# A change to a kernel

A Trainium2 kernel in raw Bass. Each change is traced through the code before it is run; then its result is given, and at the end why.

## The inputs

From the reference program:

~~~python
kernel_name = 'mk_gnn_resnorm_d1_gnn_r32_c59dbb'
_drawn_inputs = setup_inputs
def setup_inputs(seed: int=0):
    np.random.seed(seed)
    _w = jnp.asarray
    def _rec_inputs():
        import jax
        import jax.numpy as jnp
        _gk = jax.random.key(seed)
        x = -0.0003713 + 1 * jax.random.normal(jax.random.fold_in(_gk, 1), (3125, 256), jnp.float32)
        src = jax.random.randint(jax.random.fold_in(_gk, 2), (50000,), 0, 3125, jnp.int32)
        dst = jax.random.randint(jax.random.fold_in(_gk, 3), (50000,), 0, 3125, jnp.int32)
        _o = jnp.argsort(dst, stable=True)
        src = src[_o]
        dst = dst[_o]
        edge_type_8 = jax.random.randint(jax.random.fold_in(_gk, 12), (50000,), 0, 8, jnp.int32)
        return (x, src, dst, edge_type_8)
    x, src, dst, edge_type_8 = _rec_inputs()
    def _L0_gnn_setup():
        import jax, jax.numpy as jnp
        import numpy as np
        N, E = (50000, 25000)
        IN = HID = OUT = 256
        K = 3
        def _gcn_norm(edge_index, num_nodes):
            row, col = (edge_index[0], edge_index[1])
            deg = jax.ops.segment_sum(jnp.ones((edge_index.shape[1],), jnp.float32), col, num_segments=num_nodes)
            dis = jnp.where(deg > 0, jax.lax.rsqrt(jnp.maximum(deg, 1.0)), 0.0)
            return dis[row] * dis[col]
        def _tagconv(x, src, dst, norm, W, b):
            out = x @ W[0]
            h = x
            for k in range(1, K + 1):
                msg = norm[:, None] * h[src]
                h = jax.ops.segment_sum(msg, dst, num_segments=x.shape[0])
                out = out + h @ W[k]
            return out + b
        key = jax.random.key(seed)
        ks = jax.random.split(key, 9)
        s = 0.02
        return {'x': jax.random.normal(ks[0], (N, IN), dtype=jnp.float32), 'edge_index': jax.random.randint(ks[1], (2, E), 0, N, dtype=jnp.int32), 'edge_type': jax.random.randint(ks[2], (E,), 0, 8, dtype=jnp.int32), 'W1': jax.random.normal(ks[3], (K + 1, IN, HID), dtype=jnp.float32) * s, 'b1': jnp.zeros((HID,), dtype=jnp.float32), 'W2': jax.random.normal(ks[4], (K + 1, HID, HID), dtype=jnp.float32) * s, 'b2': jnp.zeros((HID,), dtype=jnp.float32), 'W3': jax.random.normal(ks[5], (K + 1, HID, OUT), dtype=jnp.float32) * s, 'b3': jnp.zeros((OUT,), dtype=jnp.float32)}
    _L0_gnn_all = _L0_gnn_setup()
    _L0_gnn_in = {k: v for k, v in _L0_gnn_all.items() if k in ('W1', 'b1', 'W2', 'b2', 'W3', 'b3')}
    del _L0_gnn_all
    return {'x': x, 'src': src, 'dst': dst, 'edge_type_8': edge_type_8, 'L0_gnn_W1': _L0_gnn_in['W1'], 'L0_gnn_b1': _L0_gnn_in['b1'], 'L0_gnn_W2': _L0_gnn_in['W2'], 'L0_gnn_b2': _L0_gnn_in['b2'], 'L0_gnn_W3': _L0_gnn_in['W3'], 'L0_gnn_b3': _L0_gnn_in['b3']}
def setup_inputs(seed=0):
    import zlib
    import numpy as np
    out = dict(_drawn_inputs(seed))
    spreads = {'L0_gnn_b1': (0.0, 0.544), 'L0_gnn_b2': (0.0, 0.1), 'L0_gnn_b3': (0.0, 0.1)}
    factors = {'L0_gnn_W1': 3.608}
    for name, (base, spread) in spreads.items():
        noise = np.random.default_rng([zlib.crc32(name.encode()), seed]).standard_normal(out[name].shape)
        drawn = base * np.exp(spread * noise) if base else spread * noise
        out[name] = jnp.asarray(drawn.astype(out[name].dtype))
    for name, factor in factors.items():
        out[name] = (out[name] * factor).astype(out[name].dtype)
    return out
~~~

## The kernel

This version passes the check below. Parts that the changes do not touch are left out, as marked.

~~~python
from contextlib import ExitStack
import concourse.bass as bass
from concourse import mybir
P = 128
N = 3125
E = 50000
F = 256
NT = 25
NP = NT * P
TAIL = N - (NT - 1) * P
GW = 11
NG = 285
BG = 95
NQ = 3
KEYS = NT * GW
WIN = 256
GRAN = 16
NR = 8
SB_ = 6
NB = 4
RB = 4
SC = 2048.0
SV = 16.0
EPS = 1e-5
NCH = -(-E // P)
PT = 9
LOW = 2.0 ** -10
HIGH = 60000.0
AMAX = 87.5
NAM = 125
ALU = mybir.AluOpType
ACT = mybir.ActivationFunctionType
AX = mybir.AxisListType
F32 = mybir.dt.float32
F16 = mybir.dt.float16
# ... lines 36 to 38 left out
U8 = mybir.dt.uint8
def rows(t):
    return P if t < NT - 1 else TAIL
def schedule():
    out = [("T", 0, 0), ("T", 0, 1)]
    for t in range(NT):
        if t + 2 < NT:
            out.append(("T", 0, t + 2))
        out.append(("P", 0, 3, t))
    for L in range(3):
        for k in (2, 1, 0):
            for t in range(NT):
                out.append(("P", L, k, t))
                if k == 0 and L < 2:
                    if t >= 1:
                        out.append(("T", L + 1, t - 1))
                    if t >= 2:
                        out.append(("P", L + 1, 3, t - 2))
        if L < 2:
            out.append(("T", L + 1, NT - 1))
            out.append(("P", L + 1, 3, NT - 2))
            out.append(("P", L + 1, 3, NT - 1))
    return out
def general_path(nc, x, edges, Ws, bb, vd, out, A8, bank, cst, dg, w, g, lnb, identf, onesf, S, s_msg):
# ... lines 63 to 65 left out
    def take(n, dt=F32):
        v = region[:, at[0]:at[0] + 4 * n].bitcast(dt)
        at[0] += 4 * n
        return v
# ... lines 70 to 72 left out
    oh = take(PT * P)
# ... lines 74 to 82 left out
    def op(name, fn, inc=1):
        line.append((name, fn, inc))
    def loop(fns, lp):
        line.append(("loop", fns, lp))
    def opened(e):
        e.sem_inc(S["s_ld"], 1)
        e.sem_inc(S["s_turn"], 1)
# ... lines 90 to 100 left out
    DG = bank[7]
# ... lines 102 to 136 left out
    def v_out(t, acc, b):
        op("dve", lambda e: e.tensor_scalar(wt, acc, cst[:, 0, t:t + 1], None, ALU.mult))
        op("sp", lambda e: e.dma_start(vd[b][t * P:(t + 1) * P, :], wt), 16)
# ... lines 140 to 144 left out
    for L in range(3):
# ... lines 146 to 229 left out
            turn += inc
        eng.wait_ge(S["s_turn"], turn)
    return run
def bass_tag_gnn_layernorm(nc, x, table, heads, edges, Ws, bs, vd, out):
    SCHED = schedule()
    pe_no, v_no, t_no = {}, {}, {}
    for it in SCHED:
# ... lines 237 to 242 left out
    vbuf = {(L, k): (L + 3 - k) % 2 for L in range(3) for k in (3, 2, 1)}
    with ExitStack() as ctx:
        def sb(name, shape, dt):
            return ctx.enter_context(nc.sbuf_tensor(name, shape, dt))
        def ps(name, shape, dt):
            return ctx.enter_context(nc.psum_tensor(name, shape, dt))
        def sem(name):
            return ctx.enter_context(nc.semaphore(name))
        A8 = sb("A8", [P, NT, NP], F8)
        V = [sb(f"V{i}", [P, NT, 512], F16) for i in range(2)]
        gT = sb("gT", [P, NT, 2, 2, P], F16)
        Whl = sb("Whl", [P, 3, 2, 4, 512], F16)
        bb = sb("bb", [P, 3, F], F32)
        identf = sb("identf", [P, P], F32)
        iotaB = sb("iotaB", [P, P], F16)
        iotaK = sb("iotaK", [P, KEYS + 1], F16)
        ones16 = sb("ones16", [P, 2], F16)
        thr = sb("thr", [P, 2, NQ], F32)
        cnt = sb("cnt", [P, 4], F32)
        idx = sb("idx", [P, 4], I32)
        dg = sb("dg", [P, 8, NT], F32)
        cst = sb("cst", [P, 5, NT], F32)
        xr = sb("xr", [P, RB, F], F32)
        t1 = sb("t1", [P, RB, F], F32)
        t2 = sb("t2", [P, 2, F], F32)
        w = sb("w", [P, RB, F], F32)
        g = sb("g", [P, RB, F], F32)
        lnb = sb("lnb", [P, RB, 12], F32)
        epst = sb("epst", [P, 2], F32)
        stat = sb("stat", [P, 12 * NT + 3], F32)
        ast = sb("ast", [P, NAM], F32)
        chk = sb("chk", [P, 40], F32)
        want = sb("want", [1, 4], F32)
        flag = sb("flag", [1, 2], I32)
        onesf = sb("onesf", [P, 2], F32)
        Wraw = V[0][:, :, :].rearrange("p a b -> p (a b)")[:, 0:12288].bitcast(F32).rearrange(
            "p (l c k n) -> p l c k n", l=3, c=2, k=4)
        v1 = V[1][:, :, :].rearrange("p a b -> p (a b)")
        Wsc = v1[:, 0:4096].bitcast(F32).rearrange("p (m n) -> p m n", m=8)
        KB = v1[:, 4096:4096 + 2 * NQ * 4 * BG].bitcast(F32).rearrange("p (q m e) -> p q m e", q=NQ, m=4)
        oh = v1[:, 6400:6400 + NR * 404].rearrange("p (r e) -> p r e", r=NR)
        g1 = gT[:, :, :, :, :].rearrange("p a b c d -> p (a b c d)")
        H = g1[:, 0:6250].bitcast(I32)
        junk = g1[:, 6256:6256 + N]
        G = g1[:, 9472:9472 + 3072].bitcast(I32).rearrange("p (q s e) -> p q s e", q=NQ, s=2)
        tmi = w[:, 0:2, :]
        tmf = t1
        bank = [ps(f"pb{i}", [P, 512], F32) for i in range(8)]
        PB = bank[0:NB]
        TB = bank[NB:NB + 2]
        DG = bank[7]
        names = ("s_h s_w s_b s_cst s_cnt s_idx s_gat s_wk s_ki s_kt s_kb s_oh s_vis s_ev s_deg s_dg s_sq s_cs "
                 "s_whi s_wp s_x s_ps s_a1 s_d1 s_a2 s_v s_gx s_g s_tp s_th s_tl s_z s_ln s_sd s_o s_dd s_st s_ck s_pk s_flag s_turn s_lp s_ld s_pl").split()
        S = {n: sem(n) for n in names}
        s_xl = [sem(f"s_xl{i}") for i in range(RB)]
# ... lines 298 to 302 left out
        def ending(eng, name):
            eng.wait_ge(S["s_flag"], 1)
            bad = eng.value_load(flag[0:1, 0:1], min_val=0, max_val=1)
            with eng.If(bad != 0):
                general(eng, name)
        def deg_after(t):
            return min(NG - 1, (P * (t + 1) - 1) // GW)
        @block.sync
        def _(sp):
            def store(t):
                sp.wait_ge(S["s_o"], t + 1)
                sp.dma_start(out[t * P:t * P + rows(t), :], g[0:rows(t), t % RB, :]).then_inc(s_ol[t % RB], 16)
            sp.dma_start(H[0:BG, :], heads.rearrange("(a n) -> a n", a=1).broadcast_to([BG, N])).then_inc(S["s_h"], 16)
            for L in range(3):
                for c in range(2):
                    sp.dma_start(Wraw[:, L, c, :, :], Ws[L][:, c * P:(c + 1) * P, :].rearrange("k f n -> f k n"))\
                      .then_inc(S["s_w"], 16)
            for L in range(3):
                sp.dma_start(bb[:, L, :], bs[L].rearrange("(a n) -> a n", a=1).broadcast_to([P, F])).then_inc(S["s_b"], 16)
            for i in range(2 * NT):
                t = i % NT
                if i >= RB:
                    if i - RB < NT:
                        sp.wait_ge(S["s_gx"], i - RB + 1)
                    else:
                        sp.wait_ge(S["s_z"], i - RB - NT + 1)
                sp.dma_start(xr[0:rows(t), i % RB, :], x[t * P:t * P + rows(t), :]).then_inc(s_xl[i % RB], 16)
                if i - NT - RB >= 0:
                    store(i - NT - RB)
            for t in range(NT - RB, NT):
                store(t)
            for i in range(RB):
                sp.wait_ge(s_ol[i], 16 * len(range(i, NT, RB)))
            ending(sp, "sp")
        @block.gpsimd
        def _(pool):
            pool.memset(identf[:, :], 0.0).then_inc(S["s_cst"], 1)
            pool.iota(thr[:, 0, :], pattern=[[GW * BG, NQ]], base=0, channel_multiplier=GW,
                      allow_small_or_imprecise_dtypes=True).then_inc(S["s_cst"], 1)
            pool.iota(thr[:, 1, :], pattern=[[GW * BG, NQ]], base=5, channel_multiplier=GW,
                      allow_small_or_imprecise_dtypes=True).then_inc(S["s_cst"], 1)
            pool.iota(iotaB[:, :], pattern=[[1, P]], base=0, channel_multiplier=0,
                      allow_small_or_imprecise_dtypes=True).then_inc(S["s_cst"], 1)
            pool.iota(iotaK[:, :], pattern=[[1, KEYS + 1]], base=-5, channel_multiplier=0,
                      allow_small_or_imprecise_dtypes=True).then_inc(S["s_cst"], 1)
            pool.memset(ones16[:, :], 1.0).then_inc(S["s_cst"], 1)
            pool.memset(epst[:, :], EPS).then_inc(S["s_cst"], 1)
            pool.memset(want[:, 0:1], float(E)).then_inc(S["s_cst"], 1)
            pool.memset(want[:, 1:2], 0.0).then_inc(S["s_cst"], 1)
            pool.memset(want[:, 2:3], 15.0).then_inc(S["s_cst"], 1)
            pool.memset(onesf[:, :], 1.0).then_inc(S["s_cst"], 1)
            pool.memset(A8[:, :, (NG - 1) * GW:NP], 0.0).then_inc(S["s_cst"], 1)
            pool.wait_ge(S["s_cst"], 1)
            pool.affine_select(out=identf[:, :], in_=identf[:, :], compare_op=ALU.not_equal, fill=1.0, base=0,
                               pattern=[[-1, P]], channel_multiplier=1).then_inc(S["s_cst"], 1)
            for q in range(NQ):
                pool.wait_ge(S["s_idx"], q + 1)
                pool.indirect_dma_start(G[0:BG, q, :, :].rearrange("p s e -> p (s e)"), None, table[:, :],
                                        bass.IndirectOffsetOnAxis(ap=idx[0:BG, q:q + 1], axis=0)).then_inc(s_gl[q], 16)
            for L in range(3):
                raw = Wraw[:, L].rearrange("p c k n -> p (c k) n")
                sc = Wsc
                hl = Whl[:, L].rearrange("p c k n -> p (c k) n")
                if L == 0:
                    pool.wait_ge(S["s_w"], 96)
                else:
                    pool.wait_ge(S["s_wp"], 3 * L)
                pool.tensor_scalar(sc, raw, SV * SC, None, ALU.mult).then_inc(S["s_wp"], 1)
                pool.wait_ge(S["s_whi"], L + 1)
                pool.wait_ge(S["s_wp"], 3 * L + 1)
                pool.tensor_scalar(raw, hl[:, :, 0:F], SC, None, ALU.mult).then_inc(S["s_wp"], 1)
                pool.wait_ge(S["s_wp"], 3 * L + 2)
                pool.tensor_tensor(hl[:, :, F:512], sc, raw, ALU.subtract).then_inc(S["s_wp"], 1)
            ending(pool, "pool")
        @block.scalar
        def _(act):
            act.wait_ge(S["s_w"], 96)
            for L in range(3):
                act.activation(Whl[:, L].rearrange("p c k n -> p (c k) n")[:, :, 0:F],
                               Wraw[:, L].rearrange("p c k n -> p (c k) n"), ACT.Copy, scale=SV).then_inc(S["s_whi"], 1)
            act.wait_ge(S["s_cst"], 12)
            for gi in range(NG):
                n = min(GW, N - gi * GW)
                act.wait_ge(S["s_vis"], gi + 1)
                act.activation(A8[:, :, gi * GW:gi * GW + n],
                               bank[gi % SB_][:, 0:KEYS].rearrange("p (a w) -> p a w", w=GW)[:, :, 0:n],
                               ACT.Copy, saturate=False).then_inc(S["s_ev"], 1)
            act.wait_ge(S["s_dg"], 2)
            act.activation(dg[:, 2, :], dg[:, 1, :], ACT.Sqrt).then_inc(S["s_sq"], 1)
            act.wait_ge(S["s_cs"], 1)
            def g_first(t):
                r = rows(t)
                act.wait_ge(s_xl[t % RB], 16 * (t // RB + 1))
                if t >= RB:
                    act.wait_ge(S["s_tp"], t - RB + 1)
                act.activation(g[:, t % RB, :], xr[:, t % RB, :], ACT.Copy,
                               scale=cst[:, 2, t:t + 1]).then_inc(S["s_gx"], 1)
            g_first(0)
            g_first(1)
            g_first(2)
            for it in SCHED:
                if it[0] == "T":
                    _, L, t = it
                    j = t_no[(L, t)]
# ... lines 407 to 427 left out
                    act.wait_ge(S["s_d1"], e + 1)
                    act.activation(V[vbuf[(L, k)]][:, t, 0:F], w[:, e % RB, :], ACT.Copy,
                                   scale=1.0 / SC).then_inc(S["s_a2"], 1)
                elif L == 2:
                    act.wait_ge(S["s_ln"], t + 1)
                    act.activation(lnb[:, t % RB, 8:9], lnb[:, t % RB, 7:8], ACT.Sqrt).then_inc(S["s_sd"], 1)
            ending(act, "act")
        @block.tensor
        def _(pe):
            pe.wait_ge(S["s_cst"], 13)
            done = 0
            def degree(t):
                pe.wait_ge(S["s_ev"], deg_after(t) + 1)
                for a in range(NT):
                    mm = pe.matmul(DG[:, t:t + 1], A8[:, a, t * P:(t + 1) * P], ones16[:, 0:1],
                                   start=(a == 0), stop=(a == NT - 1))
                mm.then_inc(S["s_deg"], 1)
            for q in range(NQ):
                pe.wait_ge(S["s_ki"], q + 1)
                for m in range(4):
                    src = tmf[0:BG, 2 + m // 2, (m % 2) * P:(m % 2 + 1) * P]
                    mm = pe.transpose(bank[6][:, m * P:m * P + BG], src, identf[0:BG, 0:BG])
                mm.then_inc(S["s_kt"], 1)
                for gl in range(BG):
                    gi = q * BG + gl
                    if gi >= SB_:
                        pe.wait_ge(S["s_ev"], gi - SB_ + 1)
                    for k in range(2):
                        vis = 2 * gi + k
                        pe.wait_ge(S["s_oh"], vis + 1)
                        mm = pe.matmul(bank[gi % SB_][:, 0:KEYS], oh[:, vis % NR, 0:P],
                                       oh[:, vis % NR, P:P + KEYS], start=(k == 0), stop=(k == 1))
                    mm.then_inc(S["s_vis"], 1)
                    if done < NT - 1 and gi >= deg_after(done) + 5:
                        degree(done)
                        done += 1
            while done < NT:
                degree(done)
                done += 1
            pe.wait_ge(S["s_wp"], 9)
            for it in SCHED:
                if it[0] == "T":
                    _, L, t = it
# ... lines 471 to 483 left out
                e = pe_no[(L, k, t)]
                if e >= NB:
                    pe.wait_ge(S["s_d1"], e - NB + 1)
                if k == 3:
                    pe.wait_ge(S["s_tl"], t_no[(L, t)] + 1)
                acc = PB[e % NB]
                for c in range(2):
# ... lines 491 to 493 left out
                                   stop=(k == 3 and c == 1), skip_group_check=True)
                if k < 3:
                    src = V[vbuf[(L, k + 1)]]
                    for a in range(NT):
                        if t == 0:
                            pe.wait_ge(S["s_v"], v_no[(L, k + 1, a)] + 1)
                        mm = pe.matmul(acc[:, :], A8[:, a, t * P:(t + 1) * P], src[:, a, :], start=False,
                                       stop=(a == NT - 1), skip_group_check=True)
# ... lines 502 to 512 left out
        def _(dve):
# ... lines 514 to 523 left out
            def link(ins):
                nonlocal kk
                kk += 1
                ins.then_inc(S["s_wk"], 1)
                dve.wait_ge(S["s_wk"], kk)
            dve.wait_ge(S["s_cst"], 13)
            for q in range(NQ):
                dve.wait_ge(s_gl[q], 16)
                s_, d_ = G[0:BG, q, 0, :], G[0:BG, q, 1, :]
# ... lines 533 to 539 left out
                link(dve.tensor_copy(t1[0:BG, 3, :], bi))
                link(dve.tensor_scalar(dl, d_, thr[0:BG, 1, q:q + 1], None, ALU.subtract))
                link(dve.tensor_tensor(sq, dl, dl, ALU.mult))
                link(dve.tensor_scalar(t1[0:BG, 0, :], sq, 25.5, 1000.0, ALU.is_gt, ALU.mult))
                link(dve.scalar_tensor_tensor(t1[0:BG, 1, :], ai, float(GW), dl, ALU.mult, ALU.add))
                dve.tensor_tensor(t1[0:BG, 2, :], t1[0:BG, 0, :], t1[0:BG, 1, :], ALU.add).then_inc(S["s_ki"], 1)
                dve.wait_ge(S["s_kt"], q + 1)
                dve.tensor_copy(KB[:, q, :, :], bank[6][:, :].rearrange("p (m e) -> p m e", m=4)[:, :, 0:BG])\
                   .then_inc(S["s_kb"], 1)
                dve.wait_ge(S["s_kb"], q + 1)
                for gl in range(BG):
                    gi = q * BG + gl
                    for k in range(2):
                        vis = 2 * gi + k
                        if vis >= NR:
                            dve.wait_ge(S["s_vis"], (vis - NR) // 2 + 1)
                        dve.tensor_scalar(oh[:, vis % NR, 0:P], iotaB[:, :], KB[:, q, 2 + k, gl:gl + 1], None,
                                          ALU.is_equal)
                        dve.tensor_scalar(oh[:, vis % NR, P:P + KEYS], iotaK[:, 0:KEYS], KB[:, q, k, gl:gl + 1],
                                          None, ALU.is_equal).then_inc(S["s_oh"], 1)
            nd = 0
            def dl_(ins):
                nonlocal nd
                nd += 1
                ins.then_inc(S["s_dd"], 1)
                dve.wait_ge(S["s_dd"], nd)
            dve.wait_ge(S["s_deg"], NT)
            dve.tensor_copy(dg[:, 0, :], DG[:, 0:NT]).then_inc(S["s_dg"], 1)
            dve.wait_ge(S["s_dg"], 1)
            dve.tensor_scalar(dg[:, 1, :], dg[:, 0, :], 1.0, None, ALU.max).then_inc(S["s_dg"], 1)
            dve.wait_ge(S["s_dg"], 2)
# ... lines 571 to 581 left out
            dve.tensor_scalar(cst[:, 4, :], dg[:, 5, :], 2.0 / (SV * SC), None, ALU.mult).then_inc(S["s_cs"], 1)
            dve.wait_ge(S["s_cs"], 1)
            dve.wait_ge(S["s_b"], 48)
            nst = nam = 0
            dve.wait_ge(S["s_whi"], 3)
            for L in range(3):
                dve.tensor_reduce(stat[:, 12 * NT + L:12 * NT + L + 1],
                                  Whl[:, L].rearrange("p c k n -> p (c k) n")[:, :, 0:F], AX.XY, ALU.max,
                                  apply_absolute_value=True).then_inc(S["s_st"], 1)
                nst += 1
            def verdict(part):
                if part == 0:
                    verdict_maxima()
                elif part == 1:
                    verdict_ranges()
                else:
                    dve.wait_ge(S["s_pk"], 2)
                    dl_(dve.tensor_copy(chk[0:1, 24:27], bank[7][0:1, 128:131]))
                    dl_(dve.tensor_tensor(chk[0:1, 28:31], chk[0:1, 24:27], want[:, 0:3], ALU.not_equal))
                    dve.tensor_reduce(flag[:, 0:1], chk[0:1, 28:31], AX.X, ALU.max).then_inc(S["s_flag"], 1)
# ... lines 602 to 614 left out
                dl_(dve.tensor_scalar(chk[0:15, 20:21], chk[0:15, 18:19], HIGH, None, ALU.is_le))
                dve.tensor_tensor(chk[0:15, 21:22], chk[0:15, 19:20], chk[0:15, 20:21],
                                  ALU.mult).then_inc(S["s_ck"], 1)
            for it in SCHED:
                if it[0] == "T":
                    _, L, t = it
                    j = t_no[(L, t)]
                    dve.wait_ge(S["s_th"], j + 1)
                    dve.scalar_tensor_tensor(gT[:, t, :, 1, :], gT[:, t, :, 0, :], -SC,
                                             TB[j % 2][:, 0:F].rearrange("p (c m) -> p c m", c=2),
                                             ALU.mult, ALU.add).then_inc(S["s_tl"], 1)
                    dve.tensor_reduce(stat[:, 9 * NT + j:9 * NT + j + 1], gT[:, t, :, 0, :], AX.XY, ALU.max,
                                      apply_absolute_value=True).then_inc(S["s_st"], 1)
                    nst += 1
                    continue
                _, L, k, t = it
                e = pe_no[(L, k, t)]
                hi = PB[e % NB][:, 0:F]
                we = w[:, e % RB, :]
                if k > 0:
                    dve.wait_ge(S["s_a1"], e + 1)
                    v = v_no[(L, k, t)]
                    vb = V[vbuf[(L, k)]]
                    dve.scalar_tensor_tensor(we, hi, cst[:, 1, t:t + 1], t1[:, e % RB, :], ALU.mult,
                                             ALU.add).then_inc(S["s_d1"], 1)
                    dve.wait_ge(S["s_a2"], v + 1)
                    dve.scalar_tensor_tensor(vb[:, t, F:512], vb[:, t, 0:F], -SC, we, ALU.mult,
                                             ALU.add).then_inc(S["s_v"], 1)
                    dve.tensor_reduce(stat[:, v:v + 1], vb[:, t, 0:F], AX.X, ALU.max,
                                      apply_absolute_value=True).then_inc(S["s_st"], 1)
                    nst += 1
                    if k < 3 and nam < NAM:
                        a_, i_ = nam // 5, nam % 5
                        dve.tensor_reduce(ast[:, nam:nam + 1], A8[:, a_, 640 * i_:640 * i_ + 640].bitcast(U8), AX.X,
                                          ALU.max).then_inc(S["s_st"], 1)
                        nam += 1
                        nst += 1
# ... lines 652 to 659 left out
                    dve.wait_ge(S["s_tp"], j - RB + 1)
                    dve.tensor_scalar(g[:, j % RB, :], we, 0.0, None, ALU.max).then_inc(S["s_g"], 1)
                else:
                    i = NT + t
                    if t in (10, 15, 20):
                        verdict((t - 10) // 5)
                    dve.wait_ge(s_xl[i % RB], 16 * (i // RB + 1))
                    r = rows(t)
                    dve.tensor_tensor(t2[:, t % 2, :], xr[:, i % RB, :], bb[:, 2, :], ALU.add).then_inc(S["s_z"], 1)
# ... lines 669 to 688 left out
def kernel(**inputs):
# ... lines 690 to 694 left out
    src = _np.asarray(inputs["src"])
# ... lines 696 to 708 left out
    ap = {k: nc.dram_tensor("in_" + k, v.shape, _mybir.dt.from_np(v.dtype), kind="ExternalInput").ap()
          for k, v in arrays.items()}
    out = nc.dram_tensor("out_0", (N, F), _mybir.dt.float32, kind="ExternalOutput").ap()
    vd = [nc.dram_tensor(f"vd{i}", (NP, F), _mybir.dt.float32, kind="Internal").ap() for i in range(2)]
    bass_tag_gnn_layernorm(nc, ap["x"], ap["table"], ap["heads"], ap["edges"], [ap["W1"], ap["W2"], ap["W3"]],
                           [ap["b1"], ap["b2"], ap["b3"]], vd, out)
    r = _run(nc, [{"in_" + k: v for k, v in arrays.items()}], core_ids=[0])
    return r.results[0]["out_0"]
~~~

## The check

Each version is built for the chip and then run in the instruction-level simulator with its race detector on. The run must end, and the outputs must be finite and agree with the reference within bounds. A version can fail by a data race, a semaphore race, a deadlock, NaN or inf, wrong values, a read of memory that it has not written, or a refusal by the build. The simulator fills memory that was never written with NaN and refuses most reads of bytes that still belong to an earlier tile.

## Change 1, to the kernel above

~~~diff
--- before.py
+++ after.py
@@ -15,19 +15,22 @@
 KEYS = NT * GW
 WIN = 256
 GRAN = 16
-NR = 8
-SB_ = 6
-NB = 4
+NR = 12
+BV = 8
+NO = 3
+NB = 3
+FAR = 10000.0
 RB = 4
 SC = 2048.0
 SV = 16.0
 EPS = 1e-5
+XL = 2 * NT + 16
 NCH = -(-E // P)
 PT = 9
 LOW = 2.0 ** -10
 HIGH = 60000.0
 AMAX = 87.5
-NAM = 125
+NAM = 4 * NT
 ALU = mybir.AluOpType
 ACT = mybir.ActivationFunctionType
 AX = mybir.AxisListType
@@ -230,7 +233,23 @@
             turn += inc
         eng.wait_ge(S["s_turn"], turn)
     return run
-def bass_tag_gnn_layernorm(nc, x, table, heads, edges, Ws, bs, vd, out):
+def groups_of(t):
+    last = [-1] + [min(NG - 1, (P * (i + 1) - 1) // GW) for i in range(NT)]
+    return list(range(last[t] + 1, last[t + 1] + 1)) if t < NT else []
+def trailing(sched):
+    out = []
+    for it in sched:
+        if it[0] == "P" and it[1:3] == (0, 2):
+            t = it[3]
+            gs = [("B", gi) for gi in groups_of(t + 1)]
+            out += gs[:3] + ([("P", 0, 2, t - 1)] if t else []) + gs[3:]
+            if t == NT - 1:
+                out.append(it)
+        else:
+            out.append(it)
+    return out
+def bass_tag_gnn_layernorm(nc, x, table, heads, edges, Ws, bs, vd, degd, out):
+    TRAIL = trailing(schedule())
     SCHED = schedule()
     pe_no, v_no, t_no = {}, {}, {}
     for it in SCHED:
@@ -254,9 +273,11 @@
         Whl = sb("Whl", [P, 3, 2, 4, 512], F16)
         bb = sb("bb", [P, 3, F], F32)
         identf = sb("identf", [P, P], F32)
-        iotaB = sb("iotaB", [P, P], F16)
+        KBk = sb("KBk", [P, 2 * NG], F32)
+        KBb = sb("KBb", [P, 2 * NG + BV], F16)
+        dgw = sb("dgw", [BG, NQ, GW], F32)
+        dgT = sb("dgT", [NT, P], F32)
         iotaK = sb("iotaK", [P, KEYS + 1], F16)
-        ones16 = sb("ones16", [P, 2], F16)
         thr = sb("thr", [P, 2, NQ], F32)
         cnt = sb("cnt", [P, 4], F32)
         idx = sb("idx", [P, 4], I32)
@@ -268,19 +289,20 @@
         w = sb("w", [P, RB, F], F32)
         g = sb("g", [P, RB, F], F32)
         lnb = sb("lnb", [P, RB, 12], F32)
-        epst = sb("epst", [P, 2], F32)
+        wtmp = sb("wtmp", [P, F], F32)
         stat = sb("stat", [P, 12 * NT + 3], F32)
         ast = sb("ast", [P, NAM], F32)
         chk = sb("chk", [P, 40], F32)
         want = sb("want", [1, 4], F32)
         flag = sb("flag", [1, 2], I32)
         onesf = sb("onesf", [P, 2], F32)
-        Wraw = V[0][:, :, :].rearrange("p a b -> p (a b)")[:, 0:12288].bitcast(F32).rearrange(
-            "p (l c k n) -> p l c k n", l=3, c=2, k=4)
         v1 = V[1][:, :, :].rearrange("p a b -> p (a b)")
-        Wsc = v1[:, 0:4096].bitcast(F32).rearrange("p (m n) -> p m n", m=8)
-        KB = v1[:, 4096:4096 + 2 * NQ * 4 * BG].bitcast(F32).rearrange("p (q m e) -> p q m e", q=NQ, m=4)
-        oh = v1[:, 6400:6400 + NR * 404].rearrange("p (r e) -> p r e", r=NR)
+        Wraw = v1[:, 0:4096].bitcast(F32).rearrange("p (m n) -> p m n", m=8)
+        Wsc = v1[:, 4096:8192].bitcast(F32).rearrange("p (m n) -> p m n", m=8)
+        w12 = Whl[:, 1:3, :, :, :].rearrange("p l c k n -> p (l c k n)")
+        OB = w12[:, 0:NO * P * BV].rearrange("p (r j v) -> p r j v", r=NO, v=BV)
+        OK = w12[:, 3072:3072 + NR * 276].rearrange("p (r e) -> p r e", r=NR)
+        iotaB = w12[:, 7168:7168 + P * BV].rearrange("p (j v) -> p j v", v=BV)
         g1 = gT[:, :, :, :, :].rearrange("p a b c d -> p (a b c d)")
         H = g1[:, 0:6250].bitcast(I32)
         junk = g1[:, 6256:6256 + N]
@@ -289,9 +311,9 @@
         tmf = t1
         bank = [ps(f"pb{i}", [P, 512], F32) for i in range(8)]
         PB = bank[0:NB]
-        TB = bank[NB:NB + 2]
-        DG = bank[7]
-        names = ("s_h s_w s_b s_cst s_cnt s_idx s_gat s_wk s_ki s_kt s_kb s_oh s_vis s_ev s_deg s_dg s_sq s_cs "
+        TB = bank[3:5]
+        BB = bank[5:7]
+        names = ("s_h s_w s_b s_cst s_cnt s_idx s_gat s_wk s_ki s_kt s_kb s_oh s_vis s_ev s_ob s_dw s_dr s_dz s_dt s_wq s_wi s_deg s_dg s_sq s_cs "
                  "s_whi s_wp s_x s_ps s_a1 s_d1 s_a2 s_v s_gx s_g s_tp s_th s_tl s_z s_ln s_sd s_o s_dd s_st s_ck s_pk s_flag s_turn s_lp s_ld s_pl").split()
         S = {n: sem(n) for n in names}
         s_xl = [sem(f"s_xl{i}") for i in range(RB)]
@@ -305,30 +327,42 @@
             bad = eng.value_load(flag[0:1, 0:1], min_val=0, max_val=1)
             with eng.If(bad != 0):
                 general(eng, name)
-        def deg_after(t):
-            return min(NG - 1, (P * (t + 1) - 1) // GW)
         @block.sync
         def _(sp):
             def store(t):
                 sp.wait_ge(S["s_o"], t + 1)
                 sp.dma_start(out[t * P:t * P + rows(t), :], g[0:rows(t), t % RB, :]).then_inc(s_ol[t % RB], 16)
             sp.dma_start(H[0:BG, :], heads.rearrange("(a n) -> a n", a=1).broadcast_to([BG, N])).then_inc(S["s_h"], 16)
-            for L in range(3):
-                for c in range(2):
-                    sp.dma_start(Wraw[:, L, c, :, :], Ws[L][:, c * P:(c + 1) * P, :].rearrange("k f n -> f k n"))\
-                      .then_inc(S["s_w"], 16)
+            for c in range(2):
+                sp.dma_start(Wraw[:, 4 * c:4 * c + 4, :], Ws[0][:, c * P:(c + 1) * P, :].rearrange("k f n -> f k n"))\
+                  .then_inc(S["s_w"], 16)
+            for i in range(RB):
+                sp.dma_start(xr[:, i, :], x[i * P:(i + 1) * P, :]).then_inc(s_xl[i], 16)
             for L in range(3):
                 sp.dma_start(bb[:, L, :], bs[L].rearrange("(a n) -> a n", a=1).broadcast_to([P, F])).then_inc(S["s_b"], 16)
-            for i in range(2 * NT):
-                t = i % NT
-                if i >= RB:
-                    if i - RB < NT:
-                        sp.wait_ge(S["s_gx"], i - RB + 1)
-                    else:
-                        sp.wait_ge(S["s_z"], i - RB - NT + 1)
+            sp.wait_ge(S["s_dw"], NQ)
+            sp.dma_start(degd[0:NG * GW].rearrange("(q p w) -> p q w", q=NQ, w=GW), dgw[:, :, :])\
+              .then_inc(S["s_dr"], 16)
+            sp.wait_ge(S["s_dr"], 16)
+            sp.wait_ge(S["s_dz"], 1)
+            sp.dma_start(dgT[0:NT - 1, :], degd[0:(NT - 1) * P].rearrange("(a b) -> a b", b=P)).then_inc(S["s_dt"], 16)
+            sp.dma_start(dgT[NT - 1:NT, 0:TAIL], degd[(NT - 1) * P:N].rearrange("(a b) -> a b", a=1))\
+              .then_inc(S["s_dt"], 16)
+            for i in range(RB, XL):
+                if i < NT + RB:
+                    sp.wait_ge(S["s_gx"], i - RB + 1)
+                elif i < NT + 16 + RB:
+                    sp.wait_ge(S["s_wq"], 3 * (i - RB - NT) + 3)
+                else:
+                    sp.wait_ge(S["s_z"], i - RB - NT - 16 + 1)
+                if NT <= i < NT + 16:
+                    L, c, k = 1 + (i - NT) // 8, (i - NT) // 4 % 2, (i - NT) % 4
+                    sp.dma_start(xr[:, i % RB, :], Ws[L][k, c * P:(c + 1) * P, :]).then_inc(s_xl[i % RB], 16)
+                    continue
+                t = i if i < NT else i - NT - 16
                 sp.dma_start(xr[0:rows(t), i % RB, :], x[t * P:t * P + rows(t), :]).then_inc(s_xl[i % RB], 16)
-                if i - NT - RB >= 0:
-                    store(i - NT - RB)
+                if i - NT - 16 - RB >= 0:
+                    store(i - NT - 16 - RB)
             for t in range(NT - RB, NT):
                 store(t)
             for i in range(RB):
@@ -341,12 +375,12 @@
                       allow_small_or_imprecise_dtypes=True).then_inc(S["s_cst"], 1)
             pool.iota(thr[:, 1, :], pattern=[[GW * BG, NQ]], base=5, channel_multiplier=GW,
                       allow_small_or_imprecise_dtypes=True).then_inc(S["s_cst"], 1)
-            pool.iota(iotaB[:, :], pattern=[[1, P]], base=0, channel_multiplier=0,
+            pool.iota(iotaB, pattern=[[1, P], [0, BV]], base=0, channel_multiplier=0,
                       allow_small_or_imprecise_dtypes=True).then_inc(S["s_cst"], 1)
             pool.iota(iotaK[:, :], pattern=[[1, KEYS + 1]], base=-5, channel_multiplier=0,
                       allow_small_or_imprecise_dtypes=True).then_inc(S["s_cst"], 1)
-            pool.memset(ones16[:, :], 1.0).then_inc(S["s_cst"], 1)
-            pool.memset(epst[:, :], EPS).then_inc(S["s_cst"], 1)
+            pool.memset(KBb[:, 2 * NG:2 * NG + BV], -1.0).then_inc(S["s_cst"], 1)
+            pool.memset(dgT[:, :], 0.0).then_inc(S["s_dz"], 1)
             pool.memset(want[:, 0:1], float(E)).then_inc(S["s_cst"], 1)
             pool.memset(want[:, 1:2], 0.0).then_inc(S["s_cst"], 1)
             pool.memset(want[:, 2:3], 15.0).then_inc(S["s_cst"], 1)
@@ -359,34 +393,38 @@
                 pool.wait_ge(S["s_idx"], q + 1)
                 pool.indirect_dma_start(G[0:BG, q, :, :].rearrange("p s e -> p (s e)"), None, table[:, :],
                                         bass.IndirectOffsetOnAxis(ap=idx[0:BG, q:q + 1], axis=0)).then_inc(s_gl[q], 16)
-            for L in range(3):
-                raw = Wraw[:, L].rearrange("p c k n -> p (c k) n")
-                sc = Wsc
-                hl = Whl[:, L].rearrange("p c k n -> p (c k) n")
-                if L == 0:
-                    pool.wait_ge(S["s_w"], 96)
-                else:
-                    pool.wait_ge(S["s_wp"], 3 * L)
-                pool.tensor_scalar(sc, raw, SV * SC, None, ALU.mult).then_inc(S["s_wp"], 1)
-                pool.wait_ge(S["s_whi"], L + 1)
-                pool.wait_ge(S["s_wp"], 3 * L + 1)
-                pool.tensor_scalar(raw, hl[:, :, 0:F], SC, None, ALU.mult).then_inc(S["s_wp"], 1)
-                pool.wait_ge(S["s_wp"], 3 * L + 2)
-                pool.tensor_tensor(hl[:, :, F:512], sc, raw, ALU.subtract).then_inc(S["s_wp"], 1)
+            pool.wait_ge(S["s_w"], 32)
+            hl = Whl[:, 0].rearrange("p c k n -> p (c k) n")
+            pool.tensor_scalar(Wsc, Wraw, SV * SC, None, ALU.mult).then_inc(S["s_wp"], 1)
+            pool.wait_ge(S["s_whi"], 1)
+            pool.wait_ge(S["s_wp"], 1)
+            pool.tensor_scalar(Wraw, hl[:, :, 0:F], SC, None, ALU.mult).then_inc(S["s_wp"], 1)
+            pool.wait_ge(S["s_wp"], 2)
+            pool.tensor_tensor(hl[:, :, F:512], Wsc, Wraw, ALU.subtract).then_inc(S["s_wp"], 1)
+            for i in range(16):
+                L, c, k = 1 + i // 8, i // 4 % 2, i % 4
+                raw = xr[:, (NT + i) % RB, :]
+                pool.wait_ge(S["s_wi"], i + 1)
+                pool.tensor_scalar(raw, raw, SV * SC, None, ALU.mult).then_inc(S["s_wq"], 1)
+                pool.tensor_scalar(wtmp[:, :], Whl[:, L, c, k, 0:F], SC, None, ALU.mult).then_inc(S["s_wq"], 1)
+                pool.wait_ge(S["s_wq"], 3 * i + 2)
+                pool.tensor_tensor(Whl[:, L, c, k, F:512], raw, wtmp[:, :], ALU.subtract).then_inc(S["s_wq"], 1)
+                pool.wait_ge(S["s_wq"], 3 * i + 3)
             ending(pool, "pool")
         @block.scalar
         def _(act):
-            act.wait_ge(S["s_w"], 96)
-            for L in range(3):
-                act.activation(Whl[:, L].rearrange("p c k n -> p (c k) n")[:, :, 0:F],
-                               Wraw[:, L].rearrange("p c k n -> p (c k) n"), ACT.Copy, scale=SV).then_inc(S["s_whi"], 1)
+            act.wait_ge(S["s_w"], 32)
+            act.activation(Whl[:, 0].rearrange("p c k n -> p (c k) n")[:, :, 0:F], Wraw, ACT.Copy,
+                           scale=SV).then_inc(S["s_whi"], 1)
             act.wait_ge(S["s_cst"], 12)
-            for gi in range(NG):
+            def columns(gi):
                 n = min(GW, N - gi * GW)
                 act.wait_ge(S["s_vis"], gi + 1)
                 act.activation(A8[:, :, gi * GW:gi * GW + n],
-                               bank[gi % SB_][:, 0:KEYS].rearrange("p (a w) -> p a w", w=GW)[:, :, 0:n],
+                               BB[gi % 2][:, 0:KEYS].rearrange("p (a w) -> p a w", w=GW)[:, :, 0:n],
                                ACT.Copy, saturate=False).then_inc(S["s_ev"], 1)
+            for gi in groups_of(0):
+                columns(gi)
             act.wait_ge(S["s_dg"], 2)
             act.activation(dg[:, 2, :], dg[:, 1, :], ACT.Sqrt).then_inc(S["s_sq"], 1)
             act.wait_ge(S["s_cs"], 1)
@@ -400,7 +438,10 @@
             g_first(0)
             g_first(1)
             g_first(2)
-            for it in SCHED:
+            for it in TRAIL:
+                if it[0] == "B":
+                    columns(it[1])
+                    continue
                 if it[0] == "T":
                     _, L, t = it
                     j = t_no[(L, t)]
@@ -428,43 +469,42 @@
                     act.wait_ge(S["s_d1"], e + 1)
                     act.activation(V[vbuf[(L, k)]][:, t, 0:F], w[:, e % RB, :], ACT.Copy,
                                    scale=1.0 / SC).then_inc(S["s_a2"], 1)
+                    if (L, k) == (0, 1) and t < 16:
+                        i = NT + t
+                        act.wait_ge(s_xl[i % RB], 16 * (i // RB + 1))
+                        act.wait_ge(S["s_vis"], NG)
+                        act.activation(Whl[:, 1 + t // 8, t // 4 % 2, t % 4, 0:F], xr[:, i % RB, :], ACT.Copy,
+                                       scale=SV).then_inc(S["s_wi"], 1)
                 elif L == 2:
                     act.wait_ge(S["s_ln"], t + 1)
                     act.activation(lnb[:, t % RB, 8:9], lnb[:, t % RB, 7:8], ACT.Sqrt).then_inc(S["s_sd"], 1)
             ending(act, "act")
         @block.tensor
         def _(pe):
-            pe.wait_ge(S["s_cst"], 13)
-            done = 0
-            def degree(t):
-                pe.wait_ge(S["s_ev"], deg_after(t) + 1)
-                for a in range(NT):
-                    mm = pe.matmul(DG[:, t:t + 1], A8[:, a, t * P:(t + 1) * P], ones16[:, 0:1],
-                                   start=(a == 0), stop=(a == NT - 1))
-                mm.then_inc(S["s_deg"], 1)
+            pe.wait_ge(S["s_cst"], 12)
+            def build(gi):
+                if gi >= 2:
+                    pe.wait_ge(S["s_ev"], gi - 1)
+                pe.wait_ge(S["s_ob"], 2 * gi // BV + 1)
+                for k in range(2):
+                    vis = 2 * gi + k
+                    pe.wait_ge(S["s_oh"], vis + 1)
+                    mm = pe.matmul(BB[gi % 2][:, 0:KEYS], OB[:, vis // BV % NO, :, vis % BV],
+                                   OK[:, vis % NR, 0:KEYS], start=(k == 0), stop=(k == 1))
+                mm.then_inc(S["s_vis"], 1)
             for q in range(NQ):
                 pe.wait_ge(S["s_ki"], q + 1)
+                if q:
+                    pe.wait_ge(S["s_kb"], 2 * q)
                 for m in range(4):
                     src = tmf[0:BG, 2 + m // 2, (m % 2) * P:(m % 2 + 1) * P]
-                    mm = pe.transpose(bank[6][:, m * P:m * P + BG], src, identf[0:BG, 0:BG])
+                    mm = pe.transpose(bank[7][:, m * P:m * P + BG], src, identf[0:BG, 0:BG])
                 mm.then_inc(S["s_kt"], 1)
-                for gl in range(BG):
-                    gi = q * BG + gl
-                    if gi >= SB_:
-                        pe.wait_ge(S["s_ev"], gi - SB_ + 1)
-                    for k in range(2):
-                        vis = 2 * gi + k
-                        pe.wait_ge(S["s_oh"], vis + 1)
-                        mm = pe.matmul(bank[gi % SB_][:, 0:KEYS], oh[:, vis % NR, 0:P],
-                                       oh[:, vis % NR, P:P + KEYS], start=(k == 0), stop=(k == 1))
-                    mm.then_inc(S["s_vis"], 1)
-                    if done < NT - 1 and gi >= deg_after(done) + 5:
-                        degree(done)
-                        done += 1
-            while done < NT:
-                degree(done)
-                done += 1
-            pe.wait_ge(S["s_wp"], 9)
+            for gi in groups_of(0):
+                build(gi)
+            pe.wait_ge(S["s_dt"], 32)
+            pe.transpose(bank[7][:, 0:NT], dgT[:, :], identf[0:NT, 0:NT]).then_inc(S["s_deg"], 1)
+            pe.wait_ge(S["s_wp"], 3)
             for it in SCHED:
                 if it[0] == "T":
                     _, L, t = it
@@ -484,6 +524,8 @@
                 e = pe_no[(L, k, t)]
                 if e >= NB:
                     pe.wait_ge(S["s_d1"], e - NB + 1)
+                if (L, k, t) == (1, 3, 0):
+                    pe.wait_ge(S["s_wq"], 48)
                 if k == 3:
                     pe.wait_ge(S["s_tl"], t_no[(L, t)] + 1)
                 acc = PB[e % NB]
@@ -494,7 +536,12 @@
                                    stop=(k == 3 and c == 1), skip_group_check=True)
                 if k < 3:
                     src = V[vbuf[(L, k + 1)]]
+                    coming = groups_of(t + 1) if (L, k) == (0, 2) else []
+                    if (L, k) == (0, 2):
+                        pe.wait_ge(S["s_ev"], groups_of(t)[-1] + 1)
                     for a in range(NT):
+                        if a % 2 == 0 and a // 2 < len(coming):
+                            build(coming[a // 2])
                         if t == 0:
                             pe.wait_ge(S["s_v"], v_no[(L, k + 1, a)] + 1)
                         mm = pe.matmul(acc[:, :], A8[:, a, t * P:(t + 1) * P], src[:, a, :], start=False,
@@ -526,7 +573,7 @@
                 kk += 1
                 ins.then_inc(S["s_wk"], 1)
                 dve.wait_ge(S["s_wk"], kk)
-            dve.wait_ge(S["s_cst"], 13)
+            dve.wait_ge(S["s_cst"], 12)
             for q in range(NQ):
                 dve.wait_ge(s_gl[q], 16)
                 s_, d_ = G[0:BG, q, 0, :], G[0:BG, q, 1, :]
@@ -540,31 +587,47 @@
                 link(dve.tensor_copy(t1[0:BG, 3, :], bi))
                 link(dve.tensor_scalar(dl, d_, thr[0:BG, 1, q:q + 1], None, ALU.subtract))
                 link(dve.tensor_tensor(sq, dl, dl, ALU.mult))
-                link(dve.tensor_scalar(t1[0:BG, 0, :], sq, 25.5, 1000.0, ALU.is_gt, ALU.mult))
+                link(dve.tensor_scalar(t1[0:BG, 0, :], sq, 25.5, FAR, ALU.is_gt, ALU.mult))
                 link(dve.scalar_tensor_tensor(t1[0:BG, 1, :], ai, float(GW), dl, ALU.mult, ALU.add))
                 dve.tensor_tensor(t1[0:BG, 2, :], t1[0:BG, 0, :], t1[0:BG, 1, :], ALU.add).then_inc(S["s_ki"], 1)
+                if q:
+                    dve.wait_ge(S["s_dw"], q)
+                for i in range(GW):
+                    last = dve.tensor_scalar(junk[0:BG, i * WIN:(i + 1) * WIN], dl, float(i - 5), None, ALU.is_equal, ALU.add,
+                                             accum_out=dgw[:, q, i:i + 1])
+                last.then_inc(S["s_dw"], 1)
                 dve.wait_ge(S["s_kt"], q + 1)
-                dve.tensor_copy(KB[:, q, :, :], bank[6][:, :].rearrange("p (m e) -> p m e", m=4)[:, :, 0:BG])\
-                   .then_inc(S["s_kb"], 1)
-                dve.wait_ge(S["s_kb"], q + 1)
-                for gl in range(BG):
-                    gi = q * BG + gl
-                    for k in range(2):
-                        vis = 2 * gi + k
-                        if vis >= NR:
-                            dve.wait_ge(S["s_vis"], (vis - NR) // 2 + 1)
-                        dve.tensor_scalar(oh[:, vis % NR, 0:P], iotaB[:, :], KB[:, q, 2 + k, gl:gl + 1], None,
-                                          ALU.is_equal)
-                        dve.tensor_scalar(oh[:, vis % NR, P:P + KEYS], iotaK[:, 0:KEYS], KB[:, q, k, gl:gl + 1],
-                                          None, ALU.is_equal).then_inc(S["s_oh"], 1)
+                kt = bank[7][:, :].rearrange("p (m e) -> p m e", m=4)
+                dve.tensor_copy(KBk[:, 2 * BG * q:2 * BG * (q + 1)].rearrange("p (e k) -> p k e", k=2),
+                                kt[:, 0:2, 0:BG]).then_inc(S["s_kb"], 1)
+                dve.tensor_copy(KBb[:, 2 * BG * q:2 * BG * (q + 1)].rearrange("p (e k) -> p k e", k=2),
+                                kt[:, 2:4, 0:BG]).then_inc(S["s_kb"], 1)
+            def onehots(gi):
+                if 2 * gi % BV == 0:
+                    i = 2 * gi // BV
+                    if i == 0:
+                        dve.wait_ge(S["s_kb"], 2 * NQ)
+                    if i >= NO:
+                        dve.wait_ge(S["s_vis"], (i - NO + 1) * BV // 2)
+                    dve.tensor_tensor(OB[:, i % NO, :, :], iotaB,
+                                      KBb[:, BV * i:BV * (i + 1)].unsqueeze(1).broadcast_to([P, P, BV]),
+                                      ALU.is_equal).then_inc(S["s_ob"], 1)
+                for k in range(2):
+                    vis = 2 * gi + k
+                    if vis >= NR:
+                        dve.wait_ge(S["s_vis"], (vis - NR) // 2 + 1)
+                    dve.tensor_scalar(OK[:, vis % NR, 0:KEYS], iotaK[:, 0:KEYS], KBk[:, vis:vis + 1], None,
+                                      ALU.is_equal).then_inc(S["s_oh"], 1)
+            for gi in groups_of(0):
+                onehots(gi)
             nd = 0
             def dl_(ins):
                 nonlocal nd
                 nd += 1
                 ins.then_inc(S["s_dd"], 1)
                 dve.wait_ge(S["s_dd"], nd)
-            dve.wait_ge(S["s_deg"], NT)
-            dve.tensor_copy(dg[:, 0, :], DG[:, 0:NT]).then_inc(S["s_dg"], 1)
+            dve.wait_ge(S["s_deg"], 1)
+            dve.tensor_copy(dg[:, 0, :], bank[7][:, 0:NT]).then_inc(S["s_dg"], 1)
             dve.wait_ge(S["s_dg"], 1)
             dve.tensor_scalar(dg[:, 1, :], dg[:, 0, :], 1.0, None, ALU.max).then_inc(S["s_dg"], 1)
             dve.wait_ge(S["s_dg"], 2)
@@ -583,10 +646,9 @@
             dve.wait_ge(S["s_cs"], 1)
             dve.wait_ge(S["s_b"], 48)
             nst = nam = 0
-            dve.wait_ge(S["s_whi"], 3)
-            for L in range(3):
-                dve.tensor_reduce(stat[:, 12 * NT + L:12 * NT + L + 1],
-                                  Whl[:, L].rearrange("p c k n -> p (c k) n")[:, :, 0:F], AX.XY, ALU.max,
+            def largest(col, ap, axis):
+                nonlocal nst
+                dve.tensor_reduce(stat[:, col:col + 1], ap, axis, ALU.max,
                                   apply_absolute_value=True).then_inc(S["s_st"], 1)
                 nst += 1
             def verdict(part):
@@ -615,7 +677,10 @@
                 dl_(dve.tensor_scalar(chk[0:15, 20:21], chk[0:15, 18:19], HIGH, None, ALU.is_le))
                 dve.tensor_tensor(chk[0:15, 21:22], chk[0:15, 19:20], chk[0:15, 20:21],
                                   ALU.mult).then_inc(S["s_ck"], 1)
-            for it in SCHED:
+            for it in TRAIL:
+                if it[0] == "B":
+                    onehots(it[1])
+                    continue
                 if it[0] == "T":
                     _, L, t = it
                     j = t_no[(L, t)]
@@ -623,9 +688,8 @@
                     dve.scalar_tensor_tensor(gT[:, t, :, 1, :], gT[:, t, :, 0, :], -SC,
                                              TB[j % 2][:, 0:F].rearrange("p (c m) -> p c m", c=2),
                                              ALU.mult, ALU.add).then_inc(S["s_tl"], 1)
-                    dve.tensor_reduce(stat[:, 9 * NT + j:9 * NT + j + 1], gT[:, t, :, 0, :], AX.XY, ALU.max,
-                                      apply_absolute_value=True).then_inc(S["s_st"], 1)
-                    nst += 1
+                    if L:
+                        largest(9 * NT + j, gT[:, t, :, 0, :], AX.XY)
                     continue
                 _, L, k, t = it
                 e = pe_no[(L, k, t)]
@@ -635,17 +699,24 @@
                     dve.wait_ge(S["s_a1"], e + 1)
                     v = v_no[(L, k, t)]
                     vb = V[vbuf[(L, k)]]
+                    if (L, k) == (0, 1):
+                        largest(v_no[(0, 3, t)], vb[:, t, 0:F], AX.X)
                     dve.scalar_tensor_tensor(we, hi, cst[:, 1, t:t + 1], t1[:, e % RB, :], ALU.mult,
                                              ALU.add).then_inc(S["s_d1"], 1)
                     dve.wait_ge(S["s_a2"], v + 1)
                     dve.scalar_tensor_tensor(vb[:, t, F:512], vb[:, t, 0:F], -SC, we, ALU.mult,
                                              ALU.add).then_inc(S["s_v"], 1)
-                    dve.tensor_reduce(stat[:, v:v + 1], vb[:, t, 0:F], AX.X, ALU.max,
-                                      apply_absolute_value=True).then_inc(S["s_st"], 1)
-                    nst += 1
-                    if k < 3 and nam < NAM:
-                        a_, i_ = nam // 5, nam % 5
-                        dve.tensor_reduce(ast[:, nam:nam + 1], A8[:, a_, 640 * i_:640 * i_ + 640].bitcast(U8), AX.X,
+                    if (L, k) not in ((0, 3), (0, 2)):
+                        largest(v, vb[:, t, 0:F], AX.X)
+                    if (L, k) == (0, 1):
+                        largest(9 * NT + t, gT[:, t, :, 0, :], AX.XY)
+                        v2 = v_no[(0, 2, t)]
+                        largest(v2, V[vbuf[(0, 2)]][:, t, 0:F], AX.X)
+                    if (L, k) == (1, 1) and t < 3:
+                        largest(12 * NT + t, Whl[:, t].rearrange("p c k n -> p (c k) n")[:, :, 0:F], AX.XY)
+                    if k < 3 and (L, k) not in ((0, 2), (0, 1)) and nam < NAM:
+                        a_, i_ = nam // 4, nam % 4
+                        dve.tensor_reduce(ast[:, nam:nam + 1], A8[:, a_, 800 * i_:800 * i_ + 800].bitcast(U8), AX.X,
                                           ALU.max).then_inc(S["s_st"], 1)
                         nam += 1
                         nst += 1
@@ -660,7 +731,7 @@
                     dve.wait_ge(S["s_tp"], j - RB + 1)
                     dve.tensor_scalar(g[:, j % RB, :], we, 0.0, None, ALU.max).then_inc(S["s_g"], 1)
                 else:
-                    i = NT + t
+                    i = NT + 16 + t
                     if t in (10, 15, 20):
                         verdict((t - 10) // 5)
                     dve.wait_ge(s_xl[i % RB], 16 * (i // RB + 1))
@@ -709,8 +780,9 @@
     ap = {k: nc.dram_tensor("in_" + k, v.shape, _mybir.dt.from_np(v.dtype), kind="ExternalInput").ap()
           for k, v in arrays.items()}
     out = nc.dram_tensor("out_0", (N, F), _mybir.dt.float32, kind="ExternalOutput").ap()
+    degd = nc.dram_tensor("degd", (NG * GW,), _mybir.dt.float32, kind="Internal").ap()
     vd = [nc.dram_tensor(f"vd{i}", (NP, F), _mybir.dt.float32, kind="Internal").ap() for i in range(2)]
     bass_tag_gnn_layernorm(nc, ap["x"], ap["table"], ap["heads"], ap["edges"], [ap["W1"], ap["W2"], ap["W3"]],
-                           [ap["b1"], ap["b2"], ap["b3"]], vd, out)
+                           [ap["b1"], ap["b2"], ap["b3"]], vd, degd, out)
     r = _run(nc, [{"in_" + k: v for k, v in arrays.items()}], core_ids=[0])
     return r.results[0]["out_0"]
~~~

### Trace

1. Hunks in order.
- Constants: `NR` 12, `BV` 8, `NO` 3, `NB` 3, `FAR`, `XL` 66, `NAM` 100.
- `groups_of`/`trailing`: a DVE and ScalarE order with "B" items, P(0,2) one tile late.
- SBUF: adds `KBk`, `KBb`, `dgw`, `dgT`, `wtmp`; drops `ones16`, `epst`. `Wraw`/`Wsc` go into V[1]; `OB`/`OK`/`iotaB` into `Whl[:,1:3]`.
- PSUM: PB 0-2, TB 3-4, BB 5-6, bank 7 for transposes.
- SP: degrees through `degd`; 16 weight tiles through `xr`.
- Pool: 12 `s_cst` increments, weight splits on `s_wp`, `s_wq`.
- ScalarE: `columns`, late `s_wi`.
- PE: `build` inside P(0,2).
- DVE: `dgw` counts, `onehots`, deferred `largest`.
- Host: `degd`.

2. Does SBUF fit? Bytes per partition: A8 80000, V 51200, gT 25600, Whl 24576, bb 3072, identf 512, KBk 2280, KBb 1156, dgw 132, dgT 512, iotaK 552, thr/cnt/idx 56, dg+cst 1300, xr+t1+w+g 16384, t2 2048, lnb 192, wtmp 1024, stat 1212, ast 400, chk/want/flag/onesf 192. The sum is 212400. The Trainium skill's SBUF page gives about 208 KiB after the descriptor scratch. About 400 bytes remain; rounding each tensor to 32 bytes costs about 240. It fits, narrowly.

3. Aliases inside `w12`, 8192 halves: OB ends at 3072, OK at 3072+12·276 = 6384, iotaB runs 7168..8192. They are disjoint. Can late weights overwrite them live? ScalarE's write follows `act.wait_ge(S["s_vis"], NG)`. Each PE visit waited on `s_ob` and `s_oh`, so the last DVE read of iotaB and the last PE reads are behind 285. Pool writes the low half after `s_wi`. Closed.

4. `s_cst` count: identf 1, thr 2-3, iotaB 4, iotaK 5, KBb tail 6, want 7-9, onesf 10, A8 11, affine 12. The waits on 12 therefore cover all; `dgT` is on `s_dz`, which SP waits for.

5. Key unpacking. The destination `"p (e k) -> p k e"` puts group e, part k at 2·BG·q+2e+k, which is `vis`. The last OB batch, i=71, reads KBb 568..575; 568-569 are data, 570-575 the memset tail. `s_kb` reaches 6, as `2 * NQ` asks. PE rewrites bank 7 for q only after `s_kb` ≥ 2q.

6. Degrees. `dl` compared with i-5 for i=0..10 counts each of a group's 11 nodes; the column is `dgw[:, q, i]`. Slices of `junk` end at 2816 < 3125 and do not overlap; the next q waits on `s_dw`. The tensor behind `dl` is set in omitted lines, which are not guessed at. SP waits 3, stores 3135 values, waits 16, and loads 24 rows plus 53 values, the rest of row 24 being zero. PE waits 32 for both loads. The transpose yields [128, 25]. Its overwrite of bank 7 follows the `s_oh` chain, itself after all `s_kb`.

7. Ring reuse of one-hots. OK slot at vis 12 waits `s_vis` ≥ 1, group 0 finished: correct. At vis 569 it waits 279, and the slot's old visit 557 is group 278. OB batch 3 waits 4, groups 0-3, exactly batch 0; batch 71 waits 276, batch 68 ending with group 275. For BB, `s_ev` ≥ gi-1 means group gi-2 was evacuated. Closed on each ring.

8. Can the interleaving deadlock? During PE's P(0,2,t), tile t+1 is built. DVE issues three groups of t+1, then P(0,2,t-1), then the rest. PE's first three builds need those one-hots and no later DVE work; the one-hots' ring waits look back six groups or more, into tile t, built during P(t-1). ScalarE evacuates the three, then handles P(t-1), whose matmuls preceded. DVE and ScalarE exchange `s_a1`, `s_d1`, `s_a2` and continue with the rest, which PE is still building. PE's own `s_d1` wait needs tile t-3. At t=0 the whole of tile 1 precedes any P; at t=24 groups 280-284 were built in P(23), and both late P items follow. Tiles have at most 12 groups, and `a // 2` reaches 12, so all get built. No cycle.

9. Does P(0,2,t) read A8 before it is filled? `pe.wait_ge(S["s_ev"], groups_of(t)[-1] + 1)`: t=0 waits 12, covering columns 0..131; t=24 waits 285. Later passes inherit 285. Filled.

10. V[1] with Wraw/Wsc: 8192 halves, written by P(0,2) for t up to 15. Pool's third `s_wp` is waited by PE before any SCHED matmul, and ScalarE reaches V[1] behind PE results. Within Pool's split, Wraw is overwritten after `s_whi` ≥ 1. Ordered.

11. `xr` ring. Loads 4..28 wait `s_gx` 1..25; 29..44 wait `s_wq` 3..48; 45..65 wait `s_z` 1..21. Weight 0 is load 25, slot 1; ScalarE waits 16·7, the seventh load into that slot (1, 5, ..., 25). Pool takes the same slot after `s_wi`. Its raw and `wtmp` are ready at 3i+2, and 3i+3 precedes reuse. Final tile 24 is load 65; DVE uses `NT + 16 + t`, matching. PE needs `s_wq` 48 before (1,3,0), while the weights arise in (0,1), earlier for all engines.

12. PSUM banks. `NB` 3 makes PE wait `s_d1` ≥ e-2, tile e-3's release, matching e % 3. `RB` 4 buffers then get an even tighter limit. PE writing BB does not share a bank with DVE reading PB or TB, as the Trainium skill's PSUM page requires.

13. Deferred maxima. (0,3,t) is read from V[0] before the DVE `s_d1`, which ScalarE awaits before overwriting it. gT of layer 0 and V[1] are read in (0,1), before T(1) and (1,3) overwrite them. All 9·25, 3·25 and 3 columns of stat are written. Sites with k 1 or 2 in layers 1 and 2 number 100 = `NAM`; 4·800 covers 3200. `verdict_maxima` and `verdict_ranges` are partly left out.

14. Legality. OB as stationary operand steps 8 elements inside a partition, with partitions in dim 0: expressible. DVE's 3-D compare has SBUF operands only. Pool touches no PSUM.

15. Forecast: no fault follows from the printed lines. The riskiest access is the late weight write over OB/OK/iotaB, closed by `act.wait_ge(S["s_vis"], NG)`. Remaining doubt lies in the omitted lines and the narrow SBUF margin. A pass is expected.

Verdict before the run: it passes the check (chance of passing: 81 in 100).

### Result

The version passed the check.

## Why change 1 passed

A near version failed with a data race:

~~~text
RaceCondition: Single-core race (core 0)
WRITE(g) without proper synchronization with prior op WRITE(g) which is DVE instruction #15, but this WRITE is only synchronized with DVE instructions through #13.
Prior Instruction I-15602 : DVE TensorScalarPtr out=[dt.float32@g_set:[[1024, 95], [1, 256]], dt.float32@dgw_set:[[33, 95], [1, 1]]] in=[dt.float32@w_set+512:[[1024, 95], [1, 256]], -5] op0=AluOpType.is_equal reverse0=False op1=AluOpType.add reverse1=False apply_transpose=False is_tensor_scalar_addr=False is_scalar_tensor_tensor=False is_tensor_tensor_scan=False negate_second_output=False 
[cut]
~~~

From that version to this one:

~~~diff
--- before.py
+++ after.py
@@ -591,6 +591,8 @@
                 link(dve.scalar_tensor_tensor(t1[0:BG, 1, :], ai, float(GW), dl, ALU.mult, ALU.add))
                 dve.tensor_tensor(t1[0:BG, 2, :], t1[0:BG, 0, :], t1[0:BG, 1, :], ALU.add).then_inc(S["s_ki"], 1)
+                if q:
+                    dve.wait_ge(S["s_dw"], q)
                 for i in range(GW):
-                    last = dve.tensor_scalar(g[0:BG, i % 2, :], dl, float(i - 5), None, ALU.is_equal, ALU.add,
+                    last = dve.tensor_scalar(junk[0:BG, i * WIN:(i + 1) * WIN], dl, float(i - 5), None, ALU.is_equal, ALU.add,
                                              accum_out=dgw[:, q, i:i + 1])
                 last.then_inc(S["s_dw"], 1)
~~~

The riskiest spot is the degree counting: eleven `tensor_scalar` calls per pass, each with a discarded full-width output and a needed `accum_out`, issued back to back without `link`. The near version sent that output to `g[0:BG, i % 2, :]`, so calls two apart rewrote one slot. The message gives the earlier write: `g_set` at offset 0, `dgw_set` at offset 0, immediate -5, hence q=0, i=0. It is DVE instruction #15, and the later write is synchronized only through #13. The message cuts off before the second writer; likely it is i=2 of the same pass.

The rule comes from the message: the checker does not count DVE queue order as ordering two writes to the same bytes. The Trainium skill says DVE queues are strict FIFO, yet asks for a semaphore on a same-engine read after write; it does not say whether this write pair would harm a chip.

Here `junk[0:BG, i * WIN:(i + 1) * WIN]` gives eleven disjoint slices, 0 to 2816 of 3125. Reuse in the next pass follows `dve.wait_ge(S["s_dw"], q)`, met when the previous pass's last count is done. The printed part of the message fits a clash within a pass, since the later write is synchronized through #13 and not past #15; the slices with that wait removed were not run.

The trace in hindsight. The forecast was right. Step 6 decided it: slices that "end at 2816 < 3125 and do not overlap", and "the next q waits on `s_dw`", are exactly the two edits separating the versions, though the step did not name the write-after-write rule behind them. Recounted: 212400 bytes, 12 `s_cst` increments, batch 71 at 568..575, `s_vis` waits of 279 and 276, load 65, 100 `ast` sites. The pass settles for the simulator and build the SBUF margin of step 2 and the interleaving of step 8. The origin of `dl` in step 6 and the verdict helpers in step 13 rested on left-out lines.

To carry over. When a change adds a run of unlinked DVE instructions whose main output is thrown away, check that output's addresses as carefully as the accumulator's: each needs its own bytes, or a wait or an explicit drain before the bytes are written again.
